# A change to a kernel

A Trainium2 kernel in Tile. Each change is traced through the code before it is run; then its result is given, and at the end why.

## The inputs

From the reference program:

~~~python
kernel_name = 'mk_seq_postln_d1_jaxref_r4_c9e7ab'
_drawn_inputs = setup_inputs
def setup_inputs(seed: int=0):
    np.random.seed(seed)
    _w = jnp.asarray
    def _L0_attn_setup():
        import jax, jax.numpy as jnp
        import numpy as np
        B, T, D_MODEL, D_STATE = (8, 512, 256, 64)
        key = jax.random.key(seed)
        ks = jax.random.split(key, 11)
        def lecun(k, shape):
            fan_in = shape[0]
            return jax.random.normal(k, shape, jnp.float32) / jnp.sqrt(jnp.float32(fan_in))
        return {'x': jax.random.normal(ks[0], (B, T, D_MODEL), jnp.float32), 'W_in': lecun(ks[1], (D_MODEL, D_STATE)), 'b_in': jnp.zeros((D_STATE,), jnp.float32), 'W_gate': lecun(ks[2], (D_MODEL, D_MODEL)), 'b_gate': jnp.zeros((D_MODEL,), jnp.float32), 'A': lecun(ks[3], (D_STATE, D_STATE)), 'Bm': lecun(ks[4], (D_STATE, D_STATE)), 'C': lecun(ks[5], (D_MODEL, D_STATE)), 'D': lecun(ks[6], (D_MODEL, D_STATE)), 'W_out': lecun(ks[7], (D_MODEL, D_MODEL)), 'b_out': jnp.zeros((D_MODEL,), jnp.float32)}
    _L0_attn_in = _L0_attn_setup()
    def _L0_ffn_setup():
        import jax, jax.numpy as jnp
        import numpy as np
        def _binarize(w):
            alpha = jax.lax.stop_gradient(jnp.mean(jnp.abs(w), axis=1, keepdims=True))
            bw = alpha * jnp.sign(w)
            return w + jax.lax.stop_gradient(bw - w)
        key = jax.random.key(seed)
        k1, k2, k3, k4, k5 = jax.random.split(key, 5)
        D, H = (256, 1024)
        x = jax.random.normal(k1, (64, 196, D), dtype=jnp.float32)
        w1 = jax.random.normal(k2, (H, D), dtype=jnp.float32) * 0.02
        b1 = jax.random.normal(k3, (H,), dtype=jnp.float32) * 0.02
        w2 = jax.random.normal(k4, (D, H), dtype=jnp.float32) * 0.02
        b2 = jax.random.normal(k5, (D,), dtype=jnp.float32) * 0.02
        return {'x': x, 'w1': w1, 'b1': b1, 'w2': w2, 'b2': b2}
    _L0_ffn_in = _L0_ffn_setup()
    _d = {'L0_attn_x': _L0_attn_in['x'], 'L0_attn_W_in': _L0_attn_in['W_in'], 'L0_attn_b_in': _L0_attn_in['b_in'], 'L0_attn_W_gate': _L0_attn_in['W_gate'], 'L0_attn_b_gate': _L0_attn_in['b_gate'], 'L0_attn_A': _L0_attn_in['A'], 'L0_attn_Bm': _L0_attn_in['Bm'], 'L0_attn_C': _L0_attn_in['C'], 'L0_attn_D': _L0_attn_in['D'], 'L0_attn_W_out': _L0_attn_in['W_out'], 'L0_attn_b_out': _L0_attn_in['b_out'], 'L0_ffn_w1': _L0_ffn_in['w1'], 'L0_ffn_b1': _L0_ffn_in['b1'], 'L0_ffn_w2': _L0_ffn_in['w2'], 'L0_ffn_b2': _L0_ffn_in['b2']}
    _x0 = _d['L0_attn_x']
    _d['L0_attn_x'] = jax.random.normal(jax.random.fold_in(jax.random.key(seed), 1), (2, 4096, 256), dtype=_x0.dtype)
    del _x0
    return _d
def setup_inputs(seed=0):
    import zlib
    import numpy as np
    out = dict(_drawn_inputs(seed))
    spreads = {'L0_attn_b_in': (0.0, 0.52), 'L0_attn_b_gate': (0.0, 0.727), 'L0_attn_b_out': (0.0, 0.1)}
    factors = {'L0_ffn_b1': 8.0, 'L0_ffn_b2': 2.923}
    for name, (base, spread) in spreads.items():
        noise = np.random.default_rng([zlib.crc32(name.encode()), seed]).standard_normal(out[name].shape)
        drawn = base * np.exp(spread * noise) if base else spread * noise
        out[name] = jnp.asarray(drawn.astype(out[name].dtype))
    for name, factor in factors.items():
        out[name] = (out[name] * factor).astype(out[name].dtype)
    return out
~~~

## The kernel

This version passes the check below.

~~~python
from contextlib import ExitStack
import concourse.bass as bass
import concourse.tile as tile
from concourse import mybir
from concourse._compat import with_exitstack
from concourse.masks import make_identity
FP = mybir.dt.float32
FR = mybir.dt.float32r
I32 = mybir.dt.int32
AF = mybir.ActivationFunctionType
ALU = mybir.AluOpType
AX = mybir.AxisListType
PSUM = bass.MemoryType.PSUM
P = 128
B, T, DM, S, H = 2, 4096, 256, 64, 1024
KD = DM // P
KH = H // P
SEG = 64
L = T // SEG
WARM = 40
N = 512
W = B * SEG
SPC = N // W
NC = L // SPC
TB = N // P
EPS = 1e-5
TOL = 2.0**-20
TGB = 9
XTB = 8
EARLY = 500
TOP, LOW = slice(0, S), slice(S, P)
@with_exitstack
def gated_recurrence_then_binary_ffn(
    ctx: ExitStack,
    tc: tile.TileContext,
    x: bass.AP,
    xT: bass.AP,
    W_in_AB: bass.AP,
    biases: bass.AP,
    W_gate: bass.AP,
    CD: bass.AP,
    W_out: bass.AP,
    b_out: bass.AP,
    w1: bass.AP,
    w1T: bass.AP,
    w2T: bass.AP,
    b2: bass.AP,
    out: bass.AP,
):
    nc = tc.nc
    cp = ctx.enter_context(tc.tile_pool(name="const", bufs=1))
    xp = ctx.enter_context(tc.tile_pool(name="xin", bufs=2))
    wk = ctx.enter_context(tc.tile_pool(name="work", bufs=2))
    sm = ctx.enter_context(tc.tile_pool(name="small", bufs=4))
    p_s = ctx.enter_context(tc.tile_pool(name="p_s", bufs=1, space=PSUM))
    p_m = ctx.enter_context(tc.tile_pool(name="p_m", bufs=1, space=PSUM))
    p_1 = ctx.enter_context(tc.tile_pool(name="p_1", bufs=3, space=PSUM))
    p_2 = ctx.enter_context(tc.tile_pool(name="p_2", bufs=1, space=PSUM))
    st = cp.tile([P, L + 1, B, SEG], FP, name="st")
    h_of, u_of = st[TOP], st[LOW]
    wab = cp.tile([P, KD * S + P], FP, name="wab")
    w_in = [wab[:, bass.ts(k, S)] for k in range(KD)]
    ab = wab[:, KD * S :]
    cd = cp.tile([P, DM], FP, name="cd")
    w_gate = cp.tile([P, KD, DM], FP, name="w_gate")
    w_out = cp.tile([P, KD, DM], FP, name="w_out")
    sg1 = cp.tile([P, KD, H], FR, name="sg1")
    sg2 = cp.tile([P, KH, DM], FR, name="sg2")
    bias_c = cp.tile([P, 1 + KD + KH], FP, name="bias_c")
    bin_c = bias_c[:, 0:1]
    b1_c = bias_c[:, 1 + KD :]
    bg_c = cp.tile([P, KD], FP, name="bg_c")
    al1 = cp.tile([P, KH], FP, name="al1")
    al2 = wk.tile([P, 2, DM], FP, tag="hlo", name="al2", bufs=3)
    bo_r = cp.tile([P, DM], FP, name="bo_r")
    b2_r = cp.tile([P, DM], FP, name="b2_r")
    al2_r = cp.tile([P, DM], FP, name="al2_r")
    ident = cp.tile([P, P], FP, name="ident")
    ones = cp.tile([P, P], FP, name="ones")
    neg_half = cp.tile([P, TB], FP, name="neg_half")
    cnt = cp.tile([P, 2], FP, name="cnt")
    flag = cp.tile([1, 1], I32, name="flag")
    flag_f = cp.tile([1, 1], FP, name="flag_f")
    x_tiles = {}
    def load_xT(c, pieces=1):
        x_tiles[c] = xp.tile([P, KD, N], FP, tag="xt", name=f"xt{c}", bufs=XTB)
        for k in range(pieces):
            cut = slice(k * KD // pieces, (k + 1) * KD // pieces)
            nc.sync.dma_start(out=x_tiles[c][:, cut, :], in_=xT[c][:, cut, :])
    FIRST = (L - WARM) // SPC
    nc.gpsimd.memset(ones, 1.0)
    nc.gpsimd.memset(ab[:, S:], 0.0)
    nc.scalar.dma_start(out=wab[:, : KD * S + S], in_=W_in_AB)
    load_xT(FIRST, KD)
    nc.scalar.dma_start(out=bias_c, in_=biases)
    nc.sync.dma_start(out=w_gate, in_=W_gate)
    nc.gpsimd.memset(h_of[:, L - WARM, :, :], 0.0)
    nc.gpsimd.memset(h_of[:, 0, :, 0:1], 0.0)
    nc.gpsimd.memset(cnt, 0.0)
    nc.gpsimd.memset(neg_half, -0.5)
    make_identity(nc, ident)
    nc.scalar.activation(flag_f, neg_half[0:1, 0:1], AF.Gelu)
    nc.vector.tensor_scalar(bg_c, bias_c[:, 1 : 1 + KD], 0.5, None, ALU.mult)
    def u_of_chunks(*visits):
        if len(visits) == 1:
            rooms = [p_1.tile([P, N], FP, tag="h", name=f"ps_u{visits[0][0]}")]
        else:
            two = p_m.tile([P, KD, N], FP, tag="m", name=f"ps_u{visits[0][0]}")
            more = p_2.tile([P, TB, DM], FP, tag="o", name=f"ps_u{visits[1][0]}")
            rooms = [two[:, 0, :], more[:, 0 : N // DM, :].rearrange("p i d -> p (i d)"), two[:, 1, :]]
        for chunks, ps in zip(visits, rooms):
            n = N * len(chunks) // 2
            parts = [(chunks[0], 0), (chunks[1], 0) if len(chunks) == 2 else (chunks[0], 1)]
            for k in range(KD):
                for (c, i), r in zip(parts, (LOW, TOP)):
                    nc.tensor.matmul(
                        ps[r, :n],
                        w_in[k],
                        x_tiles[c][:, k, bass.ts(i, n)],
                        start=k == 0,
                        stop=k == KD - 1,
                        skip_group_check=True,
                    )
            for (c, i), r in zip(parts, (LOW, TOP)):
                to = u_of[:, bass.ds(c * SPC + i * n // W, n // W)].rearrange("p j b k -> p (j b k)")
                if r is TOP and c == FIRST:
                    nc.scalar.activation(to, ps[r, :n], AF.Identity, bias=bin_c[r, :])
                else:
                    nc.vector.tensor_scalar(to, ps[r, :n], bin_c[r, :], None, ALU.add)
            have_u.update(chunks)
        yield
    p_h = p_s.tile([P, W], FP, name="ps_s")
    def idle_products(n):
        for _ in range(n):
            nc.tensor.matmul(p_h, ones, ones, start=True, stop=True)
    def steps(j):
        nc.tensor.matmul(p_h, ab, st[:, j].rearrange("p b k -> p (b k)"), start=True, stop=True)
        nc.scalar.activation(h_of[:, j + 1].rearrange("p b k -> p (b k)"), p_h[TOP, :], AF.Tanh)
    def first_states():
        nc.scalar.copy(h_of[:, 0, :, 1:SEG], h_of[:, L, :, 0 : SEG - 1])
    def compare():
        d = cp.tile([S, B, SEG - 1], FP, name="d")
        nc.vector.tensor_sub(d, h_of[:, L, :, 0 : SEG - 1], h_of[:, 0, :, 1:SEG])
        yield
        nc.vector.tensor_mul(d, d, d)
        yield
        nc.vector.tensor_scalar(d, d, TOL * TOL, None, ALU.is_le)
        yield
        nc.vector.tensor_reduce(cnt[TOP, 0:1], d, AX.XY, ALU.add)
        yield
    def count():
        nc.tensor.matmul(p_h[0:1, 0:1], ones[:, 0:1], cnt[:, 0:1], start=True, stop=True)
        nc.vector.tensor_copy(flag, p_h[0:1, 0:1])
    def load_weights():
        nc.sync.dma_start(out=cd, in_=CD)
        nc.sync.dma_start(out=w_out, in_=W_out)
        nc.sync.dma_start(out=bo_r, in_=b_out.partition_broadcast(P))
        nc.sync.dma_start(out=b2_r, in_=b2.partition_broadcast(P))
    def halve_weights():
        nc.vector.tensor_scalar(w_out, w_out, 0.5, None, ALU.mult)
        nc.vector.tensor_scalar(bo_r, bo_r, 0.5, None, ALU.mult)
    def signs(dst, src, nm):
        for i in range(2):
            neg = wk.tile([P, N], FP, tag="xlo", name=f"neg{nm}_{i}")
            nc.vector.tensor_scalar(neg, src[:, bass.ts(i, N)], 0.0, None, ALU.is_lt)
            nc.vector.scalar_tensor_tensor(
                dst[:, bass.ts(i, N)], src[:, bass.ts(i, N)], 0.0, neg, ALU.is_gt, ALU.subtract
            )
    w_tiles = {}
    def load_w(n):
        half = bass.ts(n % 2, KH // 2)
        if n < 2:
            t = wk.tile([P, H], FP, tag="h", name=f"w1t{n}")
            nc.sync.dma_start(out=t, in_=w1T[:, n, :])
            t2 = wk.tile([P, KH // 2, DM], FP, tag="xhi", name=f"w1n{n}")
            nc.sync.dma_start(out=t2, in_=w1[:, half, :])
            w_tiles[n] = t, t2
        else:
            t = wk.tile([P, KH // 2, DM], FP, tag="h", name=f"w2t{n}")
            nc.sync.dma_start(out=t, in_=w2T[:, half, :])
            w_tiles[n] = t, None
    def prepare_w(n):
        half = bass.ts(n % 2, KH // 2)
        t, t2 = w_tiles[n]
        if n < 2:
            nc.vector.tensor_reduce(al1[:, half], t2, AX.X, ALU.add, apply_absolute_value=True)
            nc.vector.tensor_scalar(al1[:, half], al1[:, half], 1.0 / DM, None, ALU.mult)
            signs(sg1[:, n, :], t, f"a{n}")
        else:
            nc.vector.tensor_reduce(
                al2[:, n % 2, :],
                t.rearrange("p j d -> p d j"),
                AX.X,
                ALU.add,
                apply_absolute_value=True,
            )
            if n == 3:
                nc.vector.tensor_add(al2[:, 0, :], al2[:, 0, :], al2[:, 1, :])
            signs(
                sg2[:, half, :].rearrange("p j d -> p (j d)"),
                t.rearrange("p j d -> p (j d)"),
                f"b{n}",
            )
    def mean_w2():
        ps = p_1.tile([P, N], FP, tag="h", name="ps_al2")
        nc.tensor.matmul(ps[:, :DM], ones, al2[:, 0, :], start=True, stop=True)
        nc.vector.tensor_scalar(al2_r, ps[:, :DM], 1.0 / H, None, ALU.mult)
        yield
    class Stats:
        def __init__(self, r, name):
            self.r, self.name = r, name
            self.bs = sm.tile([P, TB, 6], FP, tag="bs", name=f"bs_{name}")
            self.mv = sm.tile([P, TB, 2], FP, tag="mv", name=f"mv_{name}")
            self.rs = sm.tile([P, TB], FP, tag="rs", name=f"rs_{name}")
        def gather(self, blocks):
            for i in blocks:
                nc.vector.bn_stats(self.bs[:, i, :], self.r[:, i, :])
        def merge(self, blocks):
            for i in blocks:
                nc.vector.bn_aggr(self.mv[:, i, :], self.bs[:, i, :])
        def root(self, blocks):
            cut = slice(blocks[0], blocks[-1] + 1)
            rs = self.rs[:, cut]
            nc.vector.tensor_scalar(rs, self.mv[:, cut, 1], EPS, None, ALU.add)
            nc.gpsimd.tensor_tensor(rs, rs, neg_half[:, cut], ALU.pow)
        def shift(self, blocks):
            cut = slice(blocks[0], blocks[-1] + 1)
            self.sh = sm.tile([P, TB], FP, tag="nm", name=f"nm_{self.name}_{blocks[0]}")
            nc.vector.scalar_tensor_tensor(
                self.sh[:, cut], self.mv[:, cut, 0], -1.0, self.rs[:, cut], ALU.mult, ALU.mult
            )
        def apply(self, blocks, engine):
            for i in blocks:
                r, rs = self.r[:, i, :], self.rs[:, i : i + 1]
                if engine is nc.scalar:
                    nc.scalar.activation(r, r, AF.Identity, bias=self.sh[:, i : i + 1], scale=rs)
                else:
                    nc.vector.tensor_scalar(r, r, self.mv[:, i, 0:1], rs, ALU.subtract, ALU.mult)
    def all_stats(r, name):
        st = Stats(r, name)
        for what in (st.gather, st.merge, st.root):
            what(range(TB))
        return st
    held = False
    waiting = None
    def later(what, *args):
        if waiting is None:
            what(*args)
        else:
            waiting.append((what, args))
            if len(waiting) > 1 and not held:
                what, args = waiting.pop(0)
                what(*args)
    def gates(chunks, size, x_of=lambda c: x_tiles[c.c]):
        room = size[0]
        for c in chunks:
            xt_ = x_of(c)
            c.t = wk.tile([P, KD, N], FP, tag="tg", name=f"tg{c.nm}", bufs=TGB)
            for m in range(KD):
                ps = p_1.tile([P, N], FP, tag="h", name=f"ps_g{c.nm}_{m}")
                for k in range(KD):
                    i = 0
                    while i < TB:
                        n = min(room, TB - i)
                        cut = bass.ds(i * P, n * P)
                        nc.tensor.matmul(
                            ps[:, cut],
                            w_gate[:, k, bass.ts(m, P)],
                            xt_[:, k, cut],
                            start=k == 0 and i == 0,
                            stop=k == KD - 1,
                            skip_group_check=True,
                        )
                        i += n
                        room -= n
                        if k == KD - 1 and i == TB:
                            later(c.tanh, m, ps)
                        if room == 0:
                            yield
                            room = size[0]
    class Chunk:
        def __init__(self, c, name, at=lambda a, c: a[c]):
            self.c, self.nm, self.at, self.xt = c, name, at, None
            self.far = self.in_x = False
        def load_x(self):
            self.xt = xp.tile([P, KD, N], FP, tag="xt", name=f"xt_{self.nm}", bufs=XTB)
            nc.sync.dma_start(out=self.xt, in_=self.at(xT, self.c))
        def load_gate_x(self):
            load_xT(self.c)
        def load_u(self):
            self.hu = xp.tile([P, N], FP, tag="hu", name=f"hu{self.nm}", bufs=3)
            src = u_of[:, bass.ds(self.c * SPC, SPC)]
            nc.sync.dma_start(out=self.hu[LOW, :], in_=src.rearrange("p j b k -> p (j b k)"))
        def load_h(self):
            src = h_of[:, bass.ds(self.c * SPC + 1, SPC)]
            nc.sync.dma_start(out=self.hu[TOP, :], in_=src.rearrange("p j b k -> p (j b k)"))
        def load_n(self):
            c, nm = self.c, self.nm
            self.xn = xp.tile([P, TB, DM], FP, tag="xn", name=f"xn{nm}", bufs=4)
            nc.sync.dma_start(out=self.xn, in_=self.at(x, c))
        def add_row(self, r, row):
            for i in range(TB):
                nc.gpsimd.tensor_tensor(r[:, i, :], r[:, i, :], row, ALU.add)
        def gate(self):
            yield from gates([self], [TB], lambda c: c.xt)
        def tanh(self, m, ps):
            nc.scalar.activation(
                self.t[:, m, :], ps, AF.Tanh, bias=bg_c[:, m : m + 1], scale=0.5
            )
        def mix(self):
            nm, xt_ = self.nm, self.xt
            ps = p_m.tile([P, KD, N], FP, tag="m", name=f"ps_y{nm}")
            for m in range(KD):
                nc.tensor.matmul(
                    ps[:, m, :], cd[:, bass.ts(m, P)], self.hu, start=True, stop=True
                )
                if m < KD - 1:
                    yield
            self.add_row(self.xn, bo_r)
            self.d = wk.tile([P, KD, N], FP, tag="xhi", name=f"d{nm}")
            nc.vector.tensor_sub(self.d, ps, xt_)
            yield
        def mix_end(self):
            d = self.d
            nc.vector.scalar_tensor_tensor(d, self.t, 1.0, d, ALU.add, ALU.mult)
            yield
            y = self.y = self.xt if self.in_x else self.t
            nc.vector.scalar_tensor_tensor(y, self.xt, 2.0, d, ALU.mult, ALU.add)
            yield
        def project(self, half, pool=p_m, tag="m"):
            nm = self.nm
            if half == 0:
                self.ps_z = pool.tile([P, TB, DM], FP, tag=tag, name=f"ps_z{nm}")
            last = (half + 1) * TB // 2 - 1
            for i in range(half * TB // 2, last + 1):
                for k in range(KD):
                    nc.tensor.matmul(
                        self.ps_z[:, i, :],
                        self.y[:, k, bass.ts(i, P)],
                        w_out[:, k, :],
                        start=k == 0,
                        stop=k == KD - 1,
                    )
                if i < last:
                    yield
            if half == 1:
                x1 = self.x1 = self.xn
                nc.vector.scalar_tensor_tensor(x1, self.xn, 2.0, self.ps_z, ALU.mult, ALU.add)
            yield
        def stats1(self):
            self.st1 = all_stats(self.x1, f"a{self.nm}")
            yield
        def shift(self):
            self.st1.shift(range(TB))
            yield
        def norm(self, engine=nc.scalar):
            self.st1.apply(range(TB), engine)
            yield
        def turn(self, apart=False):
            nm = self.nm
            ps = p_m.tile([P, KD, N], FP, tag="m", name=f"ps_t{nm}")
            for k in range(KD):
                for i in range(TB):
                    nc.tensor.transpose(
                        ps[:, k, bass.ts(i, P)], self.x1[:, i, bass.ts(k, P)], ident
                    )
            self.hi = wk.tile([P, KD, N], FR, tag="xhi", name=f"xhi{nm}")
            self.lo = wk.tile([P, KD, N], FR, tag="xlo", name=f"xlo{nm}")
            cuts = [slice(k, k + 1) for k in range(KD)] if apart else [slice(0, KD)]
            for k in cuts:
                nc.scalar.copy(self.hi[:, k, :], ps[:, k, :])
            for k in cuts:
                nc.vector.tensor_sub(self.lo[:, k, :], ps[:, k, :], self.hi[:, k, :].bitcast(FP))
            self.h = {}
            yield
        def blocks(self):
            nm, Q = self.nm, P // 32
            xb = wk.tile([P, DM // 32, TB, 32], FP, tag="xb", name=f"xb{nm}", bufs=1)
            nc.vector.transpose(
                out=xb, in_=self.x1.rearrange("p i (b r) -> p b i r", r=32)
            )
            self.lo = wk.tile([P, KD, N], FR, tag="xlo", name=f"xlo{nm}")
            for a in range(Q):
                for q in range(Q):
                    nc.sync.dma_start(
                        out=self.lo.bitcast(FP)[bass.ts(q, 32), :, bass.ts(a, P)],
                        in_=xb[bass.ts(a, 32), q :: Q, :, :].rearrange("p k i c -> p k (i c)"),
                    )
            yield
        def split_hi(self):
            self.hi = wk.tile([P, KD, N], FR, tag="xhi", name=f"xhi{self.nm}")
            nc.scalar.copy(self.hi, self.lo.bitcast(FP))
            yield
        def split_lo(self):
            nc.vector.tensor_sub(self.lo, self.lo.bitcast(FP), self.hi.bitcast(FP))
            self.h = {}
            self.far = True
            yield
        def rest(self):
            self.add_row(self.x1, b2_r)
            yield
        def up(self, g, apart=False):
            nm = f"{self.nm}_{g}"
            h = wk.tile([P, 2, N], FP, tag="h", name=f"h{nm}")
            hi = wk.tile([P, 2, N], FR, tag="hhi", name=f"hhi{nm}", bufs=3)
            self.h[g] = h, hi
            for i in range(2):
                j = 2 * g + i
                ps = p_1.tile([P, N], FP, tag="h", name=f"ps_h{nm}_{i}")
                for n, (k, part) in enumerate((k, p) for p in (self.hi, self.lo) for k in range(KD)):
                    nc.tensor.matmul(
                        ps,
                        sg1[:, k, bass.ts(j, P)],
                        part[:, k, :],
                        start=n == 0,
                        stop=n == 2 * KD - 1,
                    )
                to = h[:, i, :]
                if self.far:
                    to = to.rearrange("p (i a c) -> p a i c", a=P // 32, c=32)
                nc.scalar.activation(
                    to,
                    ps.rearrange("p (a i c) -> p a i c", a=P // 32, c=32) if self.far else ps,
                    AF.Gelu,
                    bias=b1_c[:, j : j + 1],
                    scale=al1[:, j : j + 1],
                )
                if i == 1:
                    for part in range(2) if apart else [slice(0, 2)]:
                        nc.scalar.copy(hi[:, part, :], h[:, part, :])
                yield
        def low(self, g, apart=False):
            h, hi = self.h[g]
            lo = wk.tile([P, 2, N], FR, tag="hlo", name=f"hlo{self.nm}_{g}", bufs=3)
            for i in range(2) if apart else [slice(0, 2)]:
                nc.vector.tensor_sub(lo[:, i, :], h[:, i, :], hi[:, i, :].bitcast(FP))
            self.h[g] = hi, lo
            yield
        def down_tiles(self, apart=False):
            nm = self.nm
            self.ps_o = p_2.tile([P, TB, DM], FP, tag="o", name=f"ps_o{nm}")
            self.banks = [(self.ps_o, tb, tb % 2 == 0) for tb in range(TB)]
            if apart:
                other = p_m.tile([P, TB, DM], FP, tag="m", name=f"ps_p{nm}")
                self.banks = [((self.ps_o, other)[tb % 2], tb // 2 * 2, True) for tb in range(TB)]
        def down_part(self, j, tb):
            ps, i, first = self.banks[tb]
            for part in self.h[j // 2]:
                nc.tensor.matmul(
                    ps[:, i, :],
                    part[:, j % 2, bass.ts(tb, P)],
                    sg2[:, j, :],
                    start=j == 0 and part is self.h[j // 2][0] and first,
                    stop=j == KH - 1 and part is self.h[j // 2][1],
                    skip_group_check=True,
                )
        def scale(self, blocks=range(TB)):
            cut = slice(blocks[0], blocks[-1] + 1)
            if blocks[0] == 0:
                self.o = wk.tile([P, TB, DM], FP, tag="o", name=f"o{self.nm}", bufs=1)
            ps, i, _ = self.banks[blocks[0]]
            row = al2_r.unsqueeze(1).to_broadcast([P, len(blocks), DM])
            nc.vector.tensor_tensor(
                self.o[:, cut, :], ps[:, i : i + len(blocks), :], row, ALU.mult
            )
        def add(self, blocks=range(TB), engine=nc.vector):
            cut = slice(blocks[0], blocks[-1] + 1)
            engine.tensor_tensor(
                self.x1[:, cut, :], self.x1[:, cut, :], self.o[:, cut, :], ALU.add
            )
            yield
        def stats(self):
            self.st2 = all_stats(self.x1, f"b{self.nm}")
            yield
        def store(self, blocks=range(TB), engine=nc.vector, queue=nc.sync):
            cut = slice(blocks[0], blocks[-1] + 1)
            if engine is nc.scalar and not hasattr(self.st2, "sh"):
                self.st2.shift(blocks)
            self.st2.apply(blocks, engine)
            queue.dma_start(
                out=self.at(out, self.c)[:, cut, :], in_=self.x1[:, cut, :]
            )
            yield
        def down(self, g, apart=False):
            if g == 0:
                self.down_tiles(apart)
            for i in range(2):
                for tb in range(TB):
                    self.down_part(2 * g + i, tb)
                if i == 0:
                    yield
            if g == KH // 2 - 1:
                self.scale()
            yield
        def down_end(self):
            st2 = self.st2 = Stats(self.x1, f"b{self.nm}")
            def products(tb):
                for j in range(KH // 2, KH):
                    self.down_part(j, tb)
                self.scale(range(tb, tb + 1))
            def add(tb):
                for _ in self.add(range(tb, tb + 1), nc.gpsimd if tb < TB - 1 else nc.vector):
                    pass
            def store(tb, engine):
                cut = slice(tb, tb + 1)
                st2.apply([tb], engine)
                queue = nc.scalar if tb % 2 else nc.sync
                queue.dma_start(out=self.at(out, self.c)[:, cut, :], in_=self.x1[:, cut, :])
            for tb in range(2):
                products(tb)
                add(tb)
            st2.gather([0])
            products(2)
            add(2)
            st2.gather([1])
            st2.merge([0, 1])
            st2.root([0, 1])
            products(3)
            add(3)
            st2.shift([0, 1])
            store(0, nc.scalar)
            store(1, nc.scalar)
            st2.gather([2, 3])
            st2.merge([2, 3])
            st2.root([2, 3])
            store(2, nc.vector)
            store(3, nc.vector)
            yield
        def redo(self):
            self.load_x()
            self.load_u()
            self.load_h()
            self.load_n()
            pieces = [self.gate, self.mix, self.mix_end, lambda: self.project(0), lambda: self.project(1)]
            pieces += [self.stats1]
            pieces += [self.shift, self.norm, self.turn, self.rest]
            for g in range(KH // 2):
                pieces += [lambda g=g, f=f: f(g) for f in (self.up, self.low, self.down)]
            for piece in pieces + [self.add, self.stats, self.store]:
                for _ in piece():
                    pass
    ch = [Chunk(c, f"{c}") for c in range(NC)]
    COST = {"u": 2000, "gate": 860, "part": 640, "mix": 860, "project": 860, "turn": 860, "up": 860, "down": 860}
    plan = [*range(L - WARM, L), *range(L)]
    done = 0
    since = 0
    have_u = set()
    def ready():
        return done < len(plan) and plan[done] // SPC in have_u
    def next_steps():
        nonlocal done
        steps(plan[done])
        done += 1
        if done == WARM:
            first_states()
        for i in range(3):
            if done == WARM + (i + 1) * SPC:
                ch[i].load_h()
        if waiting and not held:
            for what, args in waiting:
                what(*args)
            waiting.clear()
    def emit(what, pieces, pace=5600):
        nonlocal since
        for _ in pieces:
            since += COST.get(what, 0)
            if since >= pace:
                since = min(since - pace, pace // 2)
                if ready():
                    next_steps()
    def step():
        if ready():
            next_steps()
    def do(i, what, *args, pace=5600):
        if not 0 <= i < len(ch):
            return
        if what == "load":
            need = WARM + (ch[i].c + 1) * SPC
            while done < need:
                next_steps()
            ch[i].load_u()
            ch[i].load_h()
        elif what in ("load_n", "load_x", "load_gate_x"):
            getattr(ch[i], what)()
        else:
            emit(what, getattr(ch[i], what)(*args), pace)
    size = [3]
    stream = gates([ch[i] for i in (6, 7, 8, 9, 0, 1, 2, 3, 4, 5, *range(10, NC))], size)
    def parts(n, pace):
        emit("part", (next(stream) for _ in range(n)), pace)
    VISITS = {
        3: [[(7, 8)]],
        10: [[(9, 10), (11, 12)]],
        25: [[(13, 14), (15, 0)]],
        40: [[(1, 2), (3, 4), (5,)]],
    }
    AROUND = {
        3: [(load_xT, 12), (load_xT, 13)],
        6: [(load_xT, 14)],
        8: [(load_w, 0)],
        11: [(load_xT, 15), (load_xT, 0)],
        13: [(load_weights,)],
        15: [(load_w, 1)],
        17: [(load_xT, 1)],
        18: [(prepare_w, 0)],
        20: [(load_xT, 2)],
        22: [(load_w, 2)],
        23: [(halve_weights,)],
        26: [(load_xT, 3), (load_xT, 4)],
        28: [(prepare_w, 1)],
        30: [(load_w, 3), (load_xT, 5)],
        34: [(prepare_w, 2)],
        36: [(ch[0].load_u,), (ch[1].load_n,)],
        40: [(ch[1].load_u,), (ch[2].load_u,)],
        42: [(prepare_w, 3)],
        43: [(ch[0].load_n,), (ch[2].load_n,), (ch[10].load_gate_x,)],
    }
    ET = mybir.EngineType
    with tc.manual_schedule(engines={ET.PE, ET.Activation, ET.DVE, ET.Pool, ET.SP}):
        waiting = []
        for c in range(FIRST + 1, FIRST + 6):
            load_xT(c)
        idle_products(7)
        emit("u", u_of_chunks((FIRST,)), 1 << 30)
        since = 0
        for p in range(48):
            for visit in VISITS.get(p, ()):
                emit("", u_of_chunks(*visit))
                emit("u", [None], EARLY)
            for what, *args in AROUND.get(p, ()):
                what(*args)
            parts(1, EARLY)
        assert done >= WARM + SPC, done
        for i in range(6):
            ch[i].xt = x_tiles[i]
        ch[0].in_x = ch[1].in_x = True
        parts(1, 600)
        do(0, "mix", pace=850)
        do(0, "mix_end")
        held = True
        parts(2, 600)
        assert done >= WARM + 2 * SPC, done
        do(1, "mix", pace=850)
        do(1, "mix_end")
        held = False
        do(0, "project", 0, p_2, "o", pace=1700)
        do(0, "project", 1, pace=1700)
        do(0, "stats1")
        assert done >= WARM + 3 * SPC, done
        do(2, "mix", pace=1700)
        do(0, "shift")
        do(1, "project", 0, p_2, "o", pace=1700)
        do(0, "norm")
        do(1, "project", 1, pace=1700)
        do(1, "stats1")
        parts(2, 1700)
        while waiting:
            next_steps()
        waiting = None
        do(0, "turn", True)
        emit("", mean_w2())
        mixed = ch[2].mix_end()
        next(mixed)
        do(1, "norm", nc.vector)
        do(0, "rest")
        next(mixed)
        parts(3, 1700)
        end = len(ch) - 1
        parts_met = compare()
        since = -1 << 40
        size[0] = TB
        for c in range(end):
            far = 0 < c < end - 1
            if far:
                do(c + 1, "shift")
                do(c + 1, "norm")
                do(c - 1, "low", 3)
                do(c + 1, "blocks")
            do(c, "up", 0)
            if c == end - 1:
                do(c - 1, "low", 3)
                do(c + 1, "shift")
                do(c + 1, "norm")
            do(c - 1, "down", 2)
            if c > 0:
                if c in (10, 11):
                    step()
                do(c + 2, "mix")
            do(c, "low", 0)
            mixed = ch[c + 2].mix_end() if 0 < c < end - 1 else iter(())
            next(mixed, None)
            if c == end - 1:
                assert done == len(plan), done
                next(parts_met)
                next(parts_met)
            do(c + 3, "load")
            do(c + 6, "load_x")
            if c > 0 and c % 2 == 0:
                do(10 + c // 2, "load_gate_x")
            do(c, "up", 1)
            step()
            do(c - 1, "down", 3)
            next(mixed, None)
            if c <= 12 or c == end - 1:
                do(c - 1, "add")
            if c <= 12:
                do(c - 1, "stats")
            if 2 <= c <= 12:
                emit("gate", (next(stream) for _ in range(KD)))
            if c == 0:
                do(c + 1, "turn")
            do(c, "low", 1)
            if c == end - 2:
                do(c - 1, "add")
            if c > 12:
                do(c - 1, "stats")
            if c == end - 1:
                next(parts_met)
                next(parts_met)
            if c < end - 2:
                do(c + 1, "rest")
            do(c, "up", 2)
            if c == end - 1:
                do(c + 1, "turn")
                do(c + 1, "rest")
            step()
            if far:
                do(c + 1, "split_hi")
            do(c, "low", 2)
            if c < end - 2:
                do(c - 1, "store", range(TB), nc.scalar)
            do(c + 3, "load_n")
            do(c, "down", 0)
            do(c + 2, "project", 0)
            if c == end - 2:
                do(c + 1, "split_lo")
                ch[c - 1].st2.shift(range(TB))
            do(c + 2, "project", 1)
            if far and c < end - 2:
                do(c + 1, "split_lo")
            do(c + 2, "stats1")
            if c == end - 2:
                do(c + 1, "rest")
            do(c, "up", 3)
            if c >= end - 2:
                do(c - 1, "store", range(TB), nc.scalar)
            step()
            do(c, "down", 1)
        count()
        do(end, "up", 0)
        do(end - 1, "low", 3)
        do(end, "low", 0)
        do(end - 1, "down", 2)
        do(end - 1, "down", 3)
        do(end, "up", 1)
        do(end - 1, "add")
        do(end - 1, "stats")
        do(end, "low", 1)
        do(end, "up", 2)
        do(end, "low", 2)
        do(end, "down", 0, True)
        do(end, "up", 3, True)
        do(end - 1, "store", range(TB), nc.scalar)
        do(end, "low", 3, True)
        do(end, "down", 1)
        do(end, "down_end")
    hs = cp.tile([P, L + 1 + 7, B], FP, name="hs")
    met = nc.values_load(flag, min_val=0, max_val=B * S * (SEG - 1))
    with tc.If(met < B * S * (SEG - 1)):
        nc.vector.memset(hs[TOP, L, :], 0.0)
        with tc.For_i(0, SEG, 1) as k:
            nc.vector.tensor_copy(hs[TOP, 0, :], hs[TOP, L, :])
            nc.vector.tensor_copy(hs[LOW, 0:L, :].unsqueeze(3), u_of[:, 0:L, :, bass.ds(k, 1)])
            for j in range(L):
                nc.tensor.matmul(p_h[:, 0:B], ab, hs[:, j, :], start=True, stop=True)
                nc.scalar.activation(hs[TOP, j + 1, :], p_h[TOP, 0:B], AF.Tanh)
            nc.vector.tensor_copy(
                h_of[:, 1 : L + 1, :, bass.ds(k, 1)], hs[TOP, 1 : L + 1, :].unsqueeze(3)
            )
        with tc.For_i(0, NC, 1) as c:
            Chunk(c, "s", lambda a, c: a[bass.ds(c, 1)].squeeze(0)).redo()
def kernel(**inputs):
    import numpy as np
    import concourse.bacc as bacc
    from concourse.bass_utils import run_bass_kernel_spmd
    v = {k.removeprefix("L0_"): np.asarray(a) for k, a in inputs.items()}
    rows = lambda a, n: np.ascontiguousarray(a.reshape(n, P, -1).transpose(1, 0, 2))
    xs = v["attn_x"].reshape(B, SEG, L, DM).transpose(2, 0, 1, 3)
    arrays = {
        "x": xs.reshape(NC, TB, P, DM).transpose(0, 2, 1, 3),
        "xT": xs.reshape(NC, N, KD, P).transpose(0, 3, 2, 1),
        "W_in_AB": np.concatenate(
            [*v["attn_W_in"].reshape(KD, P, S), np.concatenate([v["attn_A"], v["attn_Bm"]], 0)], 1
        ),
        "biases": np.concatenate(
            [
                np.concatenate([v["attn_b_in"]] * 2).reshape(P, 1),
                v["attn_b_gate"].reshape(KD, P).T,
                v["ffn_b1"].reshape(KH, P).T,
            ],
            1,
        ),
        "W_gate": rows(v["attn_W_gate"], KD),
        "CD": np.concatenate([v["attn_C"].T, v["attn_D"].T], 0),
        "W_out": rows(v["attn_W_out"], KD),
        "b_out": v["attn_b_out"],
        "w1": rows(v["ffn_w1"], KH),
        "w1T": rows(v["ffn_w1"].T, KD),
        "w2T": rows(v["ffn_w2"].T, KH),
        "b2": v["ffn_b2"],
    }
    arrays = {f"in_{k}": np.ascontiguousarray(a) for k, a in arrays.items()}
    nc = bacc.Bacc("TRN2", target_bir_lowering=False, num_devices=1)
    args = [
        nc.dram_tensor(k, a.shape, mybir.dt.from_np(a.dtype), kind="ExternalInput").ap()
        for k, a in arrays.items()
    ]
    args.append(nc.dram_tensor("out_y", (NC, P, TB, DM), FP, kind="ExternalOutput").ap())
    with tile.TileContext(nc) as tc:
        gated_recurrence_then_binary_ffn(tc, *args)
    r = run_bass_kernel_spmd(nc, [arrays], core_ids=[0])
    y = r.results[0]["out_y"].transpose(0, 2, 1, 3).reshape(L, B, SEG, DM)
    return np.ascontiguousarray(y.transpose(1, 2, 0, 3).reshape(B, T, DM))
~~~

## The check

Each version is built for the chip and then run in the instruction-level simulator with its race detector on. The run must end, and the outputs must be finite and agree with the reference within bounds. A version can fail by a data race, a semaphore race, a deadlock, NaN or inf, wrong values, a read of memory that it has not written, or a refusal by the build. The simulator fills memory that was never written with NaN and refuses most reads of bytes that still belong to an earlier tile. Tile gives a tile its slot at its first write; tiles of one tag take their slots in the order in which the code first writes them, while other ready work may be reordered; a deadlock over slots is found when the kernel is built.

## Change 1, to the kernel above

~~~diff
--- before.py
+++ after.py
@@ -229,6 +229,13 @@
             nc.vector.scalar_tensor_tensor(
                 self.sh[:, cut], self.mv[:, cut, 0], -1.0, self.rs[:, cut], ALU.mult, ALU.mult
             )
+        def shift_alone(self, blocks):
+            cut = slice(blocks[0], blocks[-1] + 1)
+            self.sh = sm.tile([P, TB], FP, tag="nm", name=f"nm_{self.name}_{blocks[0]}")
+            nc.scalar.activation(self.sh[:, cut], self.mv[:, cut, 0], AF.Identity, scale=-1.0)
+            for i in blocks:
+                sh = self.sh[:, i : i + 1]
+                nc.scalar.activation(sh, sh, AF.Identity, scale=self.rs[:, i : i + 1])
         def apply(self, blocks, engine):
             for i in blocks:
                 r, rs = self.r[:, i, :], self.rs[:, i : i + 1]
@@ -442,7 +449,10 @@
             self.banks = [(self.ps_o, tb, tb % 2 == 0) for tb in range(TB)]
             if apart:
                 other = p_m.tile([P, TB, DM], FP, tag="m", name=f"ps_p{nm}")
-                self.banks = [((self.ps_o, other)[tb % 2], tb // 2 * 2, True) for tb in range(TB)]
+                self.banks = [(self.ps_o, 0, True), (other, 0, True), self.own_bank(2)]
+        def own_bank(self, tb):
+            ps = p_1.tile([P, N], FP, tag="h", name=f"ps_q{self.nm}_{tb}")
+            return ps.rearrange("p (i d) -> p i d", d=DM), 0, True
         def down_part(self, j, tb):
             ps, i, first = self.banks[tb]
             for part in self.h[j // 2]:
@@ -485,7 +495,7 @@
             if g == 0:
                 self.down_tiles(apart)
             for i in range(2):
-                for tb in range(TB):
+                for tb in range(len(self.banks)):
                     self.down_part(2 * g + i, tb)
                 if i == 0:
                     yield
@@ -494,37 +504,38 @@
             yield
         def down_end(self):
             st2 = self.st2 = Stats(self.x1, f"b{self.nm}")
-            def products(tb):
-                for j in range(KH // 2, KH):
+            last = TB - 1
+            self.banks.append(self.own_bank(last))
+            def products(tb, blocks):
+                for j in blocks:
                     self.down_part(j, tb)
-                self.scale(range(tb, tb + 1))
-            def add(tb):
-                for _ in self.add(range(tb, tb + 1), nc.gpsimd if tb < TB - 1 else nc.vector):
+            def add(tb, engine):
+                for _ in self.add(range(tb, tb + 1), engine):
                     pass
-            def store(tb, engine):
+            def store(tb, engine, queue):
                 cut = slice(tb, tb + 1)
                 st2.apply([tb], engine)
-                queue = nc.scalar if tb % 2 else nc.sync
                 queue.dma_start(out=self.at(out, self.c)[:, cut, :], in_=self.x1[:, cut, :])
-            for tb in range(2):
-                products(tb)
-                add(tb)
-            st2.gather([0])
-            products(2)
-            add(2)
-            st2.gather([1])
-            st2.merge([0, 1])
-            st2.root([0, 1])
-            products(3)
-            add(3)
-            st2.shift([0, 1])
-            store(0, nc.scalar)
-            store(1, nc.scalar)
-            st2.gather([2, 3])
-            st2.merge([2, 3])
-            st2.root([2, 3])
-            store(2, nc.vector)
-            store(3, nc.vector)
+            for tb in range(last):
+                products(tb, range(KH // 2, KH - 2))
+            for tb in range(last):
+                products(tb, range(KH - 2, KH))
+                self.scale(range(tb, tb + 1))
+                add(tb, nc.gpsimd if tb < last - 1 else nc.vector)
+            products(last, range(KH))
+            st2.gather(range(last))
+            st2.merge(range(last))
+            st2.root(range(last))
+            self.scale([last])
+            add(last, nc.vector)
+            st2.gather([last])
+            st2.merge([last])
+            st2.root([last])
+            st2.shift_alone(range(last))
+            store(0, nc.scalar, nc.sync)
+            store(2, nc.vector, nc.sync)
+            store(1, nc.scalar, nc.scalar)
+            store(last, nc.vector, nc.sync)
             yield
         def redo(self):
             self.load_x()
~~~

### Trace

1. The hunks in order.
 - `Stats.shift_alone`: new. It makes an `nm` tile in `sm` (bufs=4), written by ScalarE from `mv` and scaled by `rs`.
 - `down_tiles(apart)`: the bank list shrinks from four entries to three: `ps_o` block 0, `other` block 0, and a new `p_1` tile of tag `h`.
 - `own_bank`: new. It makes a [P, 512] fp32 PSUM tile of tag `h`, viewed as [P, 2, 256].
 - `down`: the block loop runs over `len(self.banks)` instead of `TB`.
 - `down_end`: block 3 gets its own bank and all of `range(KH)` there. Blocks 0 to 2 run j = 4, 5 and then j = 6, 7. The adds, statistics and stores are regrouped.

2. PSUM space. `p_s` takes 1 bank (128 fp32), `p_m` 2 (4096 bytes), `p_1` 3 and `p_2` 2, so 8 banks, the limit that the Trainium skill states. The change adds no buffer, only two more tiles of tag `h`. Space closes.

3. Bank flags. For the last chunk, `down(0, True)` sets `banks` to three entries. Does block 2 start its group properly? `start=j == 0 and part is self.h[j // 2][0] and first` with `first=True` gives one start in each of three separate banks. Block 3 gets its start in `products(last, range(KH))` at j=0. No two groups share a bank, so no start clears another's written-bits. The stop falls on j=7 with the second part, for every block. For ordinary chunks `len(self.banks)` is 4, as `TB` was, so `redo` and the earlier chunks are unchanged.

4. Coverage of j. Blocks 0 to 2: `down` g=0 does j=0,1; `down` g=1 does j=2,3; `range(KH // 2, KH - 2)` is 4,5; `range(KH - 2, KH)` is 6,7. All eight are there. Block 3 gets 0 to 7 in one run. Sums are complete if the operands are still there.

5. `p_1` slots of tag `h` (3). In issue order near the end: `ps_q15_2` is first written in `down(0, True)`. Could it starve the `up` calls? `do(end, "up", 3, True)` takes two tiles, `ps_h15_3_0` and `ps_h15_3_1`. The tiles live are then ps_q15_2 and these two: three slots. `ps_q15_3` is first written in `products(last, range(KH))`. By then both Gelu reads of `ps_h15_3_*` precede it, and `self.scale(range(2, 3))` has read `ps_q15_2` earlier in program order. A slot is free by either assignment, and nothing here waits backward. This tag closes. NC is 64 / (512 // 128) = 16, so `end` is 15.

6. `p_m` and `p_2`: `other` and `ps_o` are one tile each of tags `m` and `o`, as before, and the last chunk makes no later tile of either tag. Closed.

7. SBUF operands of block 3. `down_part(j, 3)` reads `for part in self.h[j // 2]`, at j = 0..7, so it reads `self.h[0]` to `self.h[3]`. After `low`, `self.h[g] = hi, lo`, where `hi` is `wk.tile([P, 2, N], FR, tag="hhi", ..., bufs=3)` and `lo` is `tag="hlo", ..., bufs=3`. Before the change, the last reads of `h[0]` stood in `down(end, 0)` for all four blocks, and those of `h[1]` in `down(end, 1)`. Only g=2 and g=3 were read in `down_end`. Now block 3's reads of g=0 and g=1 come in `down_end`. Do four `hhi` tiles have to be live at once in three slots?

8. The tag `hhi` for chunk 15, by hand:
 - `up(0)`: `nc.scalar.copy(hi[:, part, :], h[:, part, :])` first writes hhi15_0, taking slot a.
 - `up(1)`: hhi15_1, slot b.
 - `up(2)`: hhi15_2, slot c. Chunk 14's `hhi` tiles are done with by then, since `do(end - 1, "down", 3)` precedes `do(end, "up", 1)`.
 - `do(end, "down", 0, True)`: reads hhi15_0 for blocks 0, 1, 2 only. The tile is not released, since block 3's matmul at j=0 has yet to read it.
 - `do(end, "up", 3, True)`: the copies to hhi15_3 need a slot. All of hhi15_0, hhi15_1 and hhi15_2 still have readers in `products(last, range(KH))`. No slot is free.

9. Does anything let those readers go first? The stretch stands in `tc.manual_schedule(engines={ET.PE, ET.Activation, ...})`, with TensorE's instructions in the order written. Before `products(last, range(KH))` come `products(tb, range(KH - 2, KH))` for tb = 0, 1, 2. At j=6 those read `self.h[3]`, whose `hi` is hhi15_3. So:
 - the ScalarE copy into hhi15_3 waits for the release of hhi15_0;
 - the release of hhi15_0 waits for block 3's j=0 and j=1 matmuls;
 - these stand on TensorE behind block 0's j=6 matmul;
 - that matmul waits for the copy into hhi15_3.
 The cycle is closed and does not depend on timing. The Trainium skill states that TensorE matmuls start and complete in program order, with only LDWEIGHTS pulled ahead, so the chip offers no way around it either.

10. The tag `hlo` repeats it. hlo15_0, hlo15_1 and hlo15_2 fill the three slots; `do(end, "low", 3, True)` first writes hlo15_3, while block 3 still has to read hlo15_0. `al2` used that tag too, but its last read is in `mean_w2`, long before.

11. The other operands of block 3: `h` (fp32, tag `h` in `wk`, bufs 2) is read only by the copies and by `low`, so it is not extended. `sg2` is a constant. Nothing else lives longer.

12. `shift_alone`. `nc.scalar.activation(..., self.mv[:, cut, 0], AF.Identity, scale=-1.0)` writes -mean for blocks 0..2, then each column is scaled by its own `rs`, a [P, 1] pointer operand, which the Trainium skill allows. That gives -mean * rs, the same as `shift`. `store(0)` and `store(1)` on ScalarE read `sh` columns 0 and 1, both written. `store(2)` and `store(last)` on VectorE use `mv` and `rs`. The same-engine read after write is between tracked tiles, so it is ordered.

13. Statistics and scale. `gather(range(3))`, `merge` and `root` follow the adds of blocks 0..2. `self.scale([last])` has `blocks[0]=3`, so `self.banks[3]` is the appended entry; the view [P, 1, 256] matches `row`. `self.o` exists from block 0. GpSimd gets only SBUF operands (`x1`, `o`, `rs`, `neg_half`). These are legal and read nothing unwritten.

14. Weighing. Arithmetic, flags, PSUM slots and the new ScalarE forms hold. The one fault is that block 3's delayed products keep g=0..2 of `hhi` and `hlo` alive while g=3 needs a fourth slot ahead of them in TensorE's order. It is certain on the written order and would be found when slots are allocated at build time, before any value is computed. A slot deadlock is the forecast.

Verdict before the run: it deadlocks (chance of passing: 3 in 100).

### Result

The version deadlocked.

~~~text
DeadlockException: Deadlock detected!
Tile hhi15_3_4214 (needed by I-4227, InstTensorCopy from kernel.py::437) is waiting for a slot of tag 'hhi' of pool 'work' (bufs=3); all of that tag's slots are held by hhi15_0_4098, hhi15_1_4151, hhi15_2_4182.
If the tiles on a line above must be live at the same time, raise bufs= for their tag or give some of them another tag.
  line 830, in kernel: with tile.TileContext(nc) as tc:
~~~

## Trying a fix

Steps 8 and 9 found this fault: hhi15_3_4214, written by I-4227, waits while hhi15_0_4098, hhi15_1_4151 and hhi15_2_4182 hold all three slots of 'hhi' for block 3's delayed products. Step 10's hlo15_3 needs the same cure: a slot outside its three-buffer tag.

~~~diff
--- before.py
+++ after.py
@@ -410,5 +410,6 @@
             nm = f"{self.nm}_{g}"
             h = wk.tile([P, 2, N], FP, tag="h", name=f"h{nm}")
-            hi = wk.tile([P, 2, N], FR, tag="hhi", name=f"hhi{nm}", bufs=3)
+            tag, bufs = ("tg", TGB) if apart else ("hhi", 3)
+            hi = wk.tile([P, 2, N], FR, tag=tag, name=f"hhi{nm}", bufs=bufs)
             self.h[g] = h, hi
             for i in range(2):
@@ -439,5 +440,6 @@
         def low(self, g, apart=False):
             h, hi = self.h[g]
-            lo = wk.tile([P, 2, N], FR, tag="hlo", name=f"hlo{self.nm}_{g}", bufs=3)
+            tag, bufs = ("tg", TGB) if apart else ("hlo", 3)
+            lo = wk.tile([P, 2, N], FR, tag=tag, name=f"hlo{self.nm}_{g}", bufs=bufs)
             for i in range(2) if apart else [slice(0, 2)]:
                 nc.vector.tensor_sub(lo[:, i, :], h[:, i, :], hi[:, i, :].bitcast(FP))
~~~

Only the last chunk's g=3 passes apart=True to up and low. Its two 4096-byte tiles fit the nine equal slots of tg, whose gate tiles were last read by the projections, all written earlier. Three tiles each then remain in hhi and hlo. No space is added, whereas a fourth buffer for both would cost 8192 bytes per partition in a nearly full SBUF. A fault in the regrouped ending, hidden so far, is the remaining risk; a pass is likely. Chance of passing: 90 in 100.

The patched version passed the check.

The run confirms that the version passes with both tiles in `tg`; it was not run on a chip. The patch cures the fault and gives up no part of the change. No run left out the `lo` hunk, so its need rests on the count of step 10 and not on a run. One phrase is false: "last read by the projections". For chunks 0 and 1, `self.y = self.xt if self.in_x`, so `mix_end` reads their gate tiles last, also earlier.

## Why change 1 failed

A slot of a tag comes free only after the last use, here a read, of the tile that holds it, and the engines in `tc.manual_schedule` keep the written order. The message shows the slot rule; the code fixes the order. Before the change, `down(end, 0, True)` read group 0 for all four blocks, ahead of every product of group 3, so its slots could come free in time.

On a chip. The build stops while the instructions are being ordered, so no program exists and nothing reaches a chip.

The trace in hindsight. The forecast was right. Steps 7 to 9 decided it. The message names the waiting tile and the three holders of step 8; the TensorE half of the cycle rests on the code. The `hlo` cycle of step 10 is not named by the message; the code gives it the same count, and the patched version moves that tile too, so it does not have it. The patched version, with the rest of the change kept, also supports steps 2 to 6 and 11 to 13 on banks, flags and `shift_alone`.

To carry over. When a change delays reads within a manually ordered stretch, count for every tag the tiles that the delayed reads keep live. If they fill the tag's slots, check whether anything ordered ahead of those reads waits for the next tile of that tag.
